# Quantised gated feed-forward with low-rank terms, token mixing and grouped convolution

A Trainium2 kernel in raw Bass, and a series of changes to it. Each change is traced through the code, then its result is given.

Four tiles of 512 tokens pass through eleven feed-forward chunks, ten of them 128 wide and the last 96 wide: PE multiplies split high and low operands into PSUM, ACT scales the quantised products into `a_buf` and `b_buf`, and the vector engine adds the low-rank products and forms the gated result. ACT and Pool split that result into `h_hi` and `h_lo`, which PE uses for the down projection; a grouped convolution and a rounded output layer follow. Quantised weights arrive through a ring of eight slots in groups 8 to 15 of `x_nat`, each with its own `q_in` semaphore. PSUM banks alternate between even and odd chunks. Nothing is scheduled automatically: every order across engines and DMA queues comes from an explicit semaphore count.

## The inputs

The reference program's inputs, by name, type and shape:

~~~text
x: float32 [64, 32, 512]
cond_128: float32 [64, 128]
fside_S_0: float32 [32]
L0_cond_W0: float32 [128, 128]
L0_cond_b0: float32 [128]
L0_cond_W1: float32 [128, 128]
L0_cond_b1: float32 [128]
L0_cond_W2: float32 [128, 8]
L0_cond_b2: float32 [8]
L0_cond_weight: float32 [8, 32, 32, 1]
L0_cond_bias_k: float32 [8, 32]
L0_ffn_gate_q: int32 [1376, 512]
L0_ffn_gate_scale: float32 [1376]
L0_ffn_gate_A: float32 [512, 32]
L0_ffn_gate_B: float32 [32, 1376]
L0_ffn_up_q: int32 [1376, 512]
L0_ffn_up_scale: float32 [1376]
L0_ffn_up_A: float32 [512, 32]
L0_ffn_up_B: float32 [32, 1376]
L0_ffn_down_q: int32 [512, 1376]
L0_ffn_down_scale: float32 [512]
L0_ffn_down_A: float32 [1376, 32]
L0_ffn_down_B: float32 [32, 512]
L1_cond_weight: float32 [32, 8, 9]
L1_cond_c_weight: float32 [32, 128]
L1_ffn_weight: float32 [512, 512]
~~~

## The kernel

This version passes the check below. Parts that the changes do not touch are left out, as marked.

~~~python
from contextlib import ExitStack
from concourse import mybir
F32 = mybir.dt.float32
F32R = mybir.dt.float32r
BF16 = mybir.dt.bfloat16
I32 = mybir.dt.int32
ACT = mybir.ActivationFunctionType
ALU = mybir.AluOpType
AX_X = mybir.AxisListType.X
AX_XY = mybir.AxisListType.XY
P = 128
B, S, H = 64, 32, 512
TOKENS = B * S
I = 1376
R = 32
EXPERTS = 8
TAPS, PAD = 9, 4
CONV_GROUPS = 4
Q_ZERO, Q_STEP, LR_SCALE = 7.5, 0.005, 0.02
FP8_MAX, AMAX_MIN = 448.0, 1e-12
HC = H // P
HALF = H // 2
IC = -(-I // P)
GROUPS = TOKENS // P
GB = P // S
TILE = 512
TILES = TOKENS // TILE
TG = TILE // P
PHASES = 16
PLACES = H // PHASES
EDGE = 2 * PAD
CG = S // CONV_GROUPS
PAIRS = CONV_GROUPS // 2
STEPS = ((4, 6, 6),) + ((8, 8),) * (TILES - 2) + ((8, 6, 2),)
RING = 8
BUFS = 3
WARM = (4, 2, 1, 6, 2)
LRC = R * I // P
MIX_BANK, BIAS_BANK = 5, 4
FIRST_BANK = (6, 3, 7, MIX_BANK)
EARLY = 6
XT = 12
CONV_BANKS = 4
LATE = GROUPS - TG
ACCUMULATED = (0, 1, 2, 3)
FUSED = (4, 5, 6, 8, 9, 12, 13)
LEAD = (4,)
BEHIND_STEP = {0: (5,), 1: (6,), 3: (8,), 4: (9,), 5: (12,), 6: (13,)}
BY_ACT = (1, 3, 4, 5, 7, 8)
ACT_BUFS = 3
BIAS_ON_PE = (14, 15)
BIAS_BY_POOL = (5, 7, 9, 11)
POOL_LAG = 3
X_MAX = GROUPS
X_REST, X_LAST, W_MAX, W_ALL = X_MAX + 1, X_MAX + 2, X_MAX + 3, X_MAX + 3 + H // P + 1
LAST_BANKS = (3, 5)
LAST_COLUMNS = TILE // 2
W_SPREAD = 5
W_EACH = 3
W_STEPS = 4
ROUND_SCALE, ROUND_MIN = 2.0 ** 20, 1.5 * 2.0 ** 14
COND_WIDTHS = (B, P, P, EXPERTS, 1, 1, EXPERTS, 1, 1)
PARTS = 4
STACKED = PARTS * EXPERTS
SPARE = 1856
COND_AT = tuple(sum(COND_WIDTHS[:n]) for n in range(len(COND_WIDTHS)))
COND_COLS = sum(COND_WIDTHS)
OB = P // S
def width(ic):
    return min(P, I - ic * P)
def build(nc, x, cond_pack, cond_w, cond_w_rest, bias_k, gate_q, up_q, gate_s, up_s,
          lr_a, lr_b, down_q, down_s, down_a, down_b, conv_w, ctx_w, fside, ffn_w,
          batch_mask, ident_in, turned, edges, ffn_turned, bias_row, lr_b_rows, out):
    with ExitStack() as ctx:
        def sb(name, shape, dt, stack=ctx):
            return stack.enter_context(nc.sbuf_tensor(name, shape, dt))
        def sem(name):
            return ctx.enter_context(nc.semaphore(name))
        ps = ctx.enter_context(nc.psum_tensor("ps", [P, 8, 512], F32))
# ... lines 80 to 99 left out
        mix = sb("mix", [P, GROUPS, P], F32)
        a_buf = sb("a_buf", [P, 2, TILE], F32)
        b_buf = sb("b_buf", [P, 2, TILE], F32)
        gate_sc = sb("gate_sc", [P, IC], F32)
# ... lines 104 to 110 left out
        up_w = sb("up_w", [P, HC * I], F32R, phase1)
        h_hi = sb("h_hi", [P, IC, TILE], F32R, phase1)
        h_lo = sb("h_lo", [P, IC, TILE], F32R, phase1)
        phase1.close()
        early = ExitStack()
# ... lines 116 to 158 left out
        phase2.close()
        def plain(ap):
            return ap.bitcast(F32)
        def slot_buffers(ap, count):
            parts = CONV_GROUPS + PAIRS
            return [ap[:, n * parts * P:(n + 1) * parts * P].rearrange("p (s q) -> p s q", q=P) for n in range(count)]
        xt = slot_buffers(xt_own[:], 3)
        for wide in (x1_hi, x1_lo):
            xt += slot_buffers(plain(wide[:]).rearrange("p c t -> p (c t)"), 2)
        xt += slot_buffers(plain(lr_b4[:]).rearrange("p m n -> p (m n)"), 3)
        for pair in (a_buf, b_buf):
            xt += slot_buffers(pair[:].rearrange("p m n -> p (m n)"), 1)
        scaled = [pair[:].rearrange("p m n -> p (m n)") for pair in (a_buf, b_buf)] + [xt_own[:, 0:2 * H]]
        above = y_buf[:].rearrange("p m n -> p (m n)").bitcast(BF16).rearrange("p (n q) -> p n q", n=2)
        above = [above[:, 0], above[:, 1], xt_own[:, 2 * H:3 * H].bitcast(BF16)]
# ... lines 174 to 189 left out
        conv_in, ctx_in = sem("conv_in"), sem("ctx_in")
        q_in = [sem(f"q_in{n}") for n in range(RING)]
        ffn_in = sem("ffn_in")
        out_done, out_added, x2_out = sem("out_done"), sem("out_added"), sem("x2_out")
# ... lines 194 to 210 left out
        aggb_mm, aggb_ready = sem("aggb_mm"), sem("aggb_ready")
        row_mm, row_ready, row_stored, row_in = sem("row_mm"), sem("row_ready"), sem("row_stored"), sem("row_in")
        ctx_mm, ctx_sum, ctx_full = sem("ctx_mm"), sem("ctx_sum"), sem("ctx_full")
        ctx_hi, ctx_ready = sem("ctx_hi"), sem("ctx_ready")
# ... lines 215 to 224 left out
        q_mm, l_mm = sem("q_mm"), sem("l_mm")
        ag_ready, au_ready = sem("ag_ready"), sem("au_ready")
        g_ready, u_ready = sem("g_ready"), sem("u_ready")
        silu_ready, h_ready = sem("silu_ready"), sem("h_ready")
        h_hi_ready, h_lo_ready = sem("h_hi_ready"), sem("h_lo_ready")
        down_mm = sem("down_mm")
        sum_ready, s4_hi_ready = sem("sum_ready"), sem("s4_hi_ready")
# ... lines 232 to 256 left out
        def slot_width(n):
            kind, ic = slots[n]
            return H if kind == "down" else HC * width(ic)
        def slot(n):
            return x_nat[:, GROUPS - RING + n % RING, 0:slot_width(n)].bitcast(I32)
        def slot_values(n):
            return slot(n).rearrange("p (m n) -> p m n", m=2) if slots[n][0] == "down" else slot(n)
        def slot_dram(n):
            kind, ic = slots[n]
            a = {"gate": gate_q, "up": up_q, "down": down_q}[kind]
            return a[:, H * ic:H * ic + slot_width(n)]
# ... lines 268 to 273 left out
        def bank(ic, n):
            return 4 * (ic % 2) + n
        split_buf = [a_buf[:, 1, :], b_buf[:, 1, :], a_buf[:, 0, :], b_buf[:, 0, :]]
        p_swap, p_sum = a_buf[:, 1, :], b_buf[:, 1, :]
        high_rows, low_rows = (slice(0, 64), slice(64, P)), (slice(64, P), slice(0, 64))
        t4 = [h_hi[:, IC - 1, :], h_lo[:, IC - 1, :]]
        steps = [(t, sum(STEPS[t][:n]), k) for t in range(TILES) for n, k in enumerate(STEPS[t])]
        last_step = [max(n for n, step in enumerate(steps) if step[0] == t) for t in range(TILES)]
        def flat(ap):
            return ap.rearrange("p f q -> p (f q)")
        def fused(g):
            return g in FUSED
        def accumulated(g):
            return g in ACCUMULATED
        def moved_by_act(g):
            return fused(g) or accumulated(g)
        def evicted_before(g, by_act):
            return sum(moved_by_act(e) == by_act for e in range(g))
# ... lines 292 to 297 left out
        def counted(n, slots_of):
            return sum(e in slots_of for e in range(n + 1))
# ... lines 300 to 307 left out
        def wait_complete(engine, n):
            if n in BIAS_BY_POOL:
                engine.wait_ge(z_pool, counted(n, BIAS_BY_POOL))
            else:
                wait_moved(engine, n)
        def slot_bias(n):
            bias = conv_bias[:, n * S:(n + 1) * S].rearrange("p (c o) -> p c o", o=CG)
            return bias.unsqueeze(1).to_broadcast([P, PHASES, CONV_GROUPS, CG])
        def slot_columns(buf, n):
            t, j = divmod(n, GB)
            return buf[:, t, :, j * S:(j + 1) * S]
        def conv_bank(n):
            return ps[:, n % CONV_BANKS, :].rearrange("p (c f o) -> p f c o", c=CONV_GROUPS, f=PHASES)
        def last_half(r):
            return ps[:, LAST_BANKS[r], r * LAST_COLUMNS:(r + 1) * LAST_COLUMNS]
        def conv_columns(n):
            return slot_columns(t_t, n).rearrange("p f (c o) -> p f c o", c=CONV_GROUPS)
        def halves(s, n):
            return s[:, n % 2, :].rearrange("p (v c r) -> p v c r", v=2, c=2)
        def part_rows(p, m, v):
            return p[(2 * m + v) * R:(2 * m + v + 1) * R]
        def out_rows(g):
            return out[g * P:(g + 1) * P, :]
        def x_tile(dram, t):
            return dram[t * TILE:(t + 1) * TILE, :].rearrange("(g p) h -> p g h", p=P)
        def mix_cells(src, q, b, g0, g1):
            cells = src[q * S:(q + 1) * S, :].rearrange("p (o g b) -> p b g o", g=GROUPS, b=GB)[:, b, g0:g1]
            blocks = mix[b * S:(b + 1) * S, g0:g1, b * S:(b + 1) * S].rearrange("p g (o q) -> p q g o", q=OB)[:, q]
            return blocks, cells
# ... lines 337 to 345 left out
                                 rows[:, at:at + PAD, of:of + PLACES - 1]).then_inc(done, 16)
        block = ctx.enter_context(nc.Block())
        @block.sync
        def _(sp):
            sp.dma_start(cond_in_sb[:], cond_pack).then_inc(cond_in, 16)
            sp.dma_start(cond_w_sb[:], cond_w).then_inc(mixw_in, 16)
            sp.dma_start(cond_w_left[:], cond_w_rest).then_inc(mixw_in, 16)
            sp.dma_start(ident[:], ident_in).then_inc(ident_loaded, 16)
            sp.dma_start(bias_k_sb[:], bias_k).then_inc(bias_k_in, 16)
            sp.dma_start(x_nat[:, 0:TG, :], x_tile(x, 0)).then_inc(x_in[0], 16)
            sp.dma_start(stage_lr_a[:].rearrange("p c m r -> p (c m r)"), lr_a).then_inc(lr_in, 16)
            def load_slot(n):
                if n >= RING:
                    sp.wait_ge(q_ready, n - RING + 1)
                sp.dma_start(slot(n), slot_dram(n)).then_inc(q_in[n % RING], 16)
            sp.dma_start(stage_lr_b[:].rearrange("p m n -> p (m n)"), lr_b).then_inc(lrb_in, 16)
            for n in range(4):
                load_slot(n)
            sp.dma_start(gate_sc[:], gate_s).then_inc(scale_in, 16)
            sp.dma_start(up_sc[:], up_s).then_inc(scale_in, 16)
            sp.dma_start(stage_ctx_w[:], ctx_w).then_inc(ctx_in, 16)
            sp.dma_start(stage_side[:], fside).then_inc(ctx_in, 16)
            sp.dma_start(stage_mask[:], batch_mask).then_inc(ctx_in, 16)
            sp.wait_ge(lrb_hi, 1)
            sp.wait_ge(lrb_ready, 1)
            sp.dma_start(lr_b_rows.rearrange("m v r (c n) -> (r c) m v n", n=LRC),
                         plain(lr_b_parts[:])).then_inc(lrb_stored, 16)
            for n in range(4, 6):
                load_slot(n)
            sp.wait_ge(lrb_stored, 16)
            for half in range(2):
                sp.dma_start(plain(lr_b4[half * 2 * R:(half + 1) * 2 * R]),
                             lr_b_rows.rearrange("m v r n -> (v r) m n")).then_inc(lrb_laid, 16)
            for n in range(6, RING):
                load_slot(n)
            sp.dma_start(down_sb[:], down_s).then_inc(down_in, 16)
            sp.dma_start(stage_down_a[:].rearrange("p c r -> p (c r)"), down_a).then_inc(down_in, 16)
            sp.dma_start(stage_down_b[:], down_b).then_inc(down_in, 16)
            sp.dma_start(conv_wt[:].rearrange("p s n -> p (s n)"), conv_w).then_inc(conv_in, 16)
            for n in range(RING, 2 * IC):
                load_slot(n)
            sp.dma_start(x_nat[:, TG:2 * TG, :], x_tile(x, 1)).then_inc(x_in[1], 16)
            for n in range(2 * IC, 3 * IC):
                load_slot(n)
            sp.wait_ge(q_ready, 3 * IC)
            for t in range(2, TILES):
                sp.dma_start(x_nat[:, t * TG:(t + 1) * TG, :], x_tile(x, t)).then_inc(x_in[t], 16)
            sp.wait_ge(zero_set, 1)
            for t in range(TILES):
                sp.dma_start(edges[t].rearrange("p (k q) -> p k q", q=P),
                             zeros[:].unsqueeze(1).to_broadcast([P, EDGE, P])).then_inc(edge_zero, 16)
            sp.wait_ge(edge_zero, TILES * 16)
            def load(n):
                t, j = divmod(n, GB)
                batch = slice(j * S, (j + 1) * S)
                if n == 0:
                    sp.wait_ge(stored, 3 * 16 * LATE)
                    sp.wait_ge(q_mm, 2 * TILES * IC)
                if n == 7:
                    sp.wait_ge(l_mm, 2 * TILES * IC)
                if n == 10:
                    sp.wait_ge(h_lo_ready, TILES * IC)
                if n >= LATE:
                    sp.wait_ge(stored_late, 3 * 16 * TG)
# ... lines 410 to 447 left out
        def _(pe):
            mm = nc.tensor.matmul
            def keep_clock(n):
                for _ in range(n):
                    mm(ps[:, 7, :], warm_ones[:, 0:P], warm_ones[:], start=True, stop=True)
# ... lines 453 to 498 left out
            def mixed_between(t, j):
                return j == TG - 1 and t + 1 < TILES
            def spread_bias():
                pe.wait_ge(ctx_ready, 2)
                pe.wait_ge(u_ready, TILES * IC)
                mm(ps[:, 3, :], ctx_pick[:], ctx_rhs[:].rearrange("p n o -> p (n o)"),
                   start=True, stop=True).then_inc(bias_mm, 1)
            def down(t, j):
                if j == 0:
                    pe.wait_ge(u_ready, t * IC + IC - 1)
                    if t == 0:
                        pe.wait_ge(down_ready, 1)
                if j >= 2:
                    pe.wait_ge(y_ready, t * TG + j - 1)
                for ic in range(IC):
                    k = width(ic)
                    if t == TILES - 1 and j == 0 and ic == 5:
                        spread_bias()
                    if j == 0:
                        pe.wait_ge(h_lo_ready, t * IC + ic + 1)
                        if t == 0:
                            pe.wait_ge(q_ready, 2 * IC + ic + 1)
                    if j > 0 and ic == (0 if mixed_between(t, j) else 4):
                        down_turn(t, j - 1)
                    if j > 0 and ic == 8:
                        down_low_rank(t, j - 1)
                    for part in (h_hi, h_lo):
                        first, end = ic == 0 and part is h_hi, ic == IC - 1 and part is h_lo
                        for m in range(2):
                            last = mm(ps[:, 4 + 2 * (j % 2) + m, 0:HALF + R], part[0:k, ic, j * P:(j + 1) * P],
                                      down_w[0:k, ic, m, :], start=first, stop=end)
                last.then_inc(down_mm, 1)
            def low_rank_a(c, part):
                return mm(ps[:, bank(0, 1), :], lr_a_w[:, c].rearrange("p m v r -> p (m v r)"), part[:, c, :],
                          start=c == 0 and part is x1_hi, stop=c == HC - 1 and part is x1_lo)
            def quantised_part(t, ic, m, c, part):
                if t == 0 and c == 0 and part is x1_hi:
                    pe.wait_ge(q_ready, 2 * ic + m + 1)
                w = (gate_w, up_w)[m]
                k = width(ic)
                last = mm(ps[0:k, bank(ic, 2 * m), :], w[:, H * ic + c * k:H * ic + (c + 1) * k], part[:, c, :],
                          start=c == 0 and part is x1_hi, stop=c == HC - 1 and part is x1_lo)
                if c == HC - 1 and part is x1_lo:
                    last.then_inc(q_mm, 1)
            def quantised_chunk(t, ic, m, c):
                quantised_part(t, ic, m, c, x1_hi)
                quantised_part(t, ic, m, c, x1_lo)
            def quantised(t, ic, m):
                for c in range(HC):
                    quantised_chunk(t, ic, m, c)
            def low_rank(t, ic, m):
                mm(ps[0:width(ic), bank(ic, 2 * m + 1), :], lr_b4[:, m, ic * P:ic * P + width(ic)], t4[m],
                   start=True, stop=True).then_inc(l_mm, 1)
            def spread(col, to, mm_sem):
                mm(to, amax[:, col:col + 1].to_broadcast([P, P]), ident[:], start=True, stop=True).then_inc(mm_sem, 1)
            def convolve(n):
                pe.wait_ge(xt_in[n % XT], 2 * 16 * (n // XT + 1))
                if n == 0:
                    pe.wait_ge(conv_in, 16)
                    pe.wait_ge(ctx_ready, 2)
                    pe.wait_ge(u_ready, TILES * IC)
                if n == 3:
                    pe.wait_ge(bias_kept, 1)
# ... lines 562 to 601 left out
            for t in range(TILES):
# ... lines 603 to 633 left out
                    down_low_rank(t - 1, TG - 1)
                    pe.wait_ge(y_ready, t * TG - 1)
                if t == 0:
                    pe.wait_ge(ag_ready, 1)
                    for c in range(HC - 1):
                        quantised_chunk(0, 2, 0, c)
                    pe.wait_ge(lrb_laid, 2 * 16)
                for m in range(2):
                    if t > 0:
                        if m == 1:
                            pe.wait_ge(y_ready, t * TG)
                        quantised(t, 1, m)
                    pe.wait_ge(t4_hi_ready, 2 * t + m + 1)
                    pe.wait_ge(t4_lo_ready, 2 * t + m + 1)
                    if t == 0 and m == 1:
                        pe.wait_ge(ctx_sum, 1)
                    low_rank(t, 0, m)
                    if t == 0 and m == 0:
                        quantised_chunk(0, 2, 0, HC - 1)
                low_rank(t, 1, 0)
                low_rank(t, 1, 1)
                for ic in range(2, IC):
                    for m in range(2):
                        pe.wait_ge((g_ready, u_ready)[m], t * IC + ic - 1)
                        if t == TILES - 1 and ic == W_SPREAD and m == 0:
                            pe.wait_ge(wmax, 1)
                            spread(W_ALL, ps[:, bank(ic, 1), 0:P], w_row_mm)
                        if t > 0 or ic > 2 or m > 0:
                            quantised(t, ic, m)
                        if t == TILES - 1 and ic == W_SPREAD and m == 0:
                            pe.wait_ge(w_steps, 1)
                        low_rank(t, ic, m)
                for j in range(TG):
                    down(t, j)
                    if t + 1 < TILES and j == TG - 2:
                        if t == 0:
                            pe.wait_ge(mix_rest, OB * GB)
                        condition(t + 1)
            for n in range(GROUPS - 1):
                convolve(n)
                if n == 0:
                    down_turn(TILES - 1, TG - 1)
                if n == 1:
                    down_low_rank(TILES - 1, TG - 1)
            def keep_clock_late(n):
                for _ in range(n):
                    mm(ps[:, 7, :], t16[:, 0, 0, :], flat(t16[:, 0, 0:TG, :]), start=True, stop=True)
            convolve_last()
            pe.wait_ge(v_ready, TG)
            keep_clock_late(1)
            pe.wait_ge(x_rest, 1)
            spread(X_REST, ps[:, 6, 0:P], x_row_mm)
            pe.wait_ge(amax_ready, GROUPS + 1)
            spread(X_LAST, ps[:, 6, P:2 * P], x_row_mm)
            keep_clock_late(4)
            def add_input(g):
                if g >= 8:
                    wait_evicted(pe, g - 8)
                mm(ps[:, g % 8, :], diag[:], x_nat[:, g, :], start=True, stop=False).then_inc(add_mm, 1)
# ... lines 693 to 718 left out
        def _(act):
            copy, activation = ACT.Copy, nc.scalar.activation
            def load_table(n, func):
                activation(stat[:, 3 + n:4 + n], ones[0:B, 0:1], func)
# ... lines 723 to 740 left out
            def split_high(t, c):
                act.wait_ge(xs_ready, t * HC + c + 1)
                activation(x1_hi[:, c, :], split_buf[c], copy).then_inc(x1_hi_ready, 1)
            def split_mixed(t):
                for c in range(HC):
                    split_high(t, c)
# ... lines 747 to 764 left out
            def spread_rest(q):
                act.wait_ge(mix_saved, 1)
                for b in range(GB):
                    activation(*mix_cells(mix_kept[:], q, b, TG, GROUPS), copy).then_inc(mix_rest, 1)
# ... lines 769 to 773 left out
            def repeated_high(t):
                for m, rows in enumerate(high_rows):
                    act.wait_ge(p_sum_ready, 2 * t + m + 1)
                    activation(t4[m][rows], p_sum[rows], copy).then_inc(t4_hi_ready, 1)
# ... lines 778 to 790 left out
            def keep_turned(t, j):
                n = t * TG + j
                act.wait_ge(turn_mm, n + 1)
                activation(t4d[:, j * P:(j + 1) * P], ps[:, 5 + 2 * (j % 2), 0:P], copy).then_inc(t4d_ready, 1)
            def h_high(t, ic):
                n = t * IC + ic
                act.wait_ge(h_ready, n + 1)
                k = width(ic)
                activation(h_hi[0:k, ic, :], a_buf[0:k, ic % 2, :], copy).then_inc(h_hi_ready, 1)
            def magnitude(n):
                wait_complete(act, n)
# ... lines 802 to 804 left out
            def conv_evict(n):
                act.wait_ge(conv_mm, n + 1)
                act.wait_ge(amax_ready, n + 1)
                activation(conv_columns(n), conv_bank(n), copy).then_inc(z_act, 1)
            def conv_evict_raw(n):
                act.wait_ge(conv_mm, n + 1)
                activation(conv_columns(n), conv_bank(n), copy).then_inc(z_raw, 1)
# ... lines 812 to 819 left out
            def unit_diagonal():
                act.wait_ge(w_steps, 6)
                activation(diag[:], ident[:], copy, scale=w_unit_inv).then_inc(diag_unit, 1)
            for t in range(TILES):
# ... lines 824 to 829 left out
                for ic in range(IC):
                    n = t * IC + ic
                    k = width(ic)
                    act.wait_ge(q_mm, 2 * n + 1)
                    if ic >= 2:
                        act.wait_ge(h_lo_ready, n - 1)
                    activation(a_buf[0:k, ic % 2, :], ps[0:k, bank(ic, 0), :], copy,
                               scale=gate_sc[0:k, ic:ic + 1]).then_inc(ag_ready, 1)
                    if ic == 0:
                        repeated_high(t)
# ... lines 840 to 842 left out
                    activation(b_buf[0:k, ic % 2, :], ps[0:k, bank(ic, 2), :], copy,
                               scale=up_sc[0:k, ic:ic + 1]).then_inc(au_ready, 1)
                    if t == 0 and ic == 2:
                        down_weights_high()
                    if ic >= 1:
                        h_high(t, ic - 1)
                    if ic == 3 and t == 0:
                        convolution_high()
                    act.wait_ge(g_ready, n + 1)
                    activation(a_buf[0:k, ic % 2, :], a_buf[0:k, ic % 2, :], ACT.Silu).then_inc(silu_ready, 1)
                    if t == 0 and 4 <= ic < 4 + OB:
                        spread_rest(ic - 4)
# ... lines 855 to 916 left out
                if g == 2 * TG:
                    scale_step(8)
                if moved_by_act(g):
                    if accumulated(g):
                        act.wait_ge(x2_out, len(ACCUMULATED) * 16)
                    act.wait_ge(ffn_mm, TG * last_step[g // TG] + g % TG + 1)
                    activation(x_nat[:, g, :], ps[:, g % 8, :], copy, scale=out_scale).then_inc(o_act, 1)
            wait_evicted(act, LATE + 1)
            act.dma_start(out_rows(LATE + 1), x_nat[:, LATE + 1, :]).then_inc(out_done, 16)
        @block.gpsimd
        def _(pool):
            nc.gpsimd.memset(att[:, 0:PARTS // 2, :], 0.0).then_inc(att_zero, 1)
            nc.gpsimd.memset(mix[:], 0.0).then_inc(mix_zero, 1)
            nc.gpsimd.memset(zeros[:], 0.0).then_inc(zero_set, 1)
            pool.wait_ge(lrb_hi, 1)
            nc.gpsimd.tensor_tensor(lr_b_parts[:, :, 1, :], stage_lr_b[:], plain(lr_b_parts[:, :, 0, :]),
                                    ALU.subtract).then_inc(lrb_ready, 1)
            pool.wait_ge(row_ready, 1)
            nc.gpsimd.dma_start(bias_row, row_sb).then_inc(row_stored, 16)
            for t in range(TILES):
                for ic in range(IC):
                    n = t * IC + ic
                    k = width(ic)
                    pool.wait_ge(h_hi_ready, n + 1)
                    nc.gpsimd.tensor_tensor(h_lo[0:k, ic, :], a_buf[0:k, ic % 2, :], plain(h_hi[0:k, ic, :]),
                                            ALU.subtract).then_inc(h_lo_ready, 1)
                    if n == 4:
                        pool.wait_ge(row_stored, 16)
                        nc.gpsimd.dma_start(agg_b[:, TILE:],
                                            bias_row.rearrange("b o -> (b o)")[TILE:].partition_broadcast(P)
                                            ).then_inc(row_in, 16)
                for j in range(TG if t + 1 < TILES else TG - 1):
                    n = t * TG + j
                    pool.wait_ge(y_ready, n + 1)
                    nc.gpsimd.tensor_tensor(x_nat[:, n, :], y_buf[:, j % 2, :], x_nat[:, n, :],
                                            ALU.add).then_inc(x2_ready, 1)
            pool.wait_ge(bias_kept, 1)
            for n in BIAS_BY_POOL:
                pool.wait_ge(z_raw, counted(n, BIAS_BY_POOL))
                nc.gpsimd.tensor_tensor(conv_columns(n), conv_columns(n), slot_bias(n), ALU.add).then_inc(z_pool, 1)
            pool.wait_ge(diag_unit, 1)
            pool.wait_ge(x_steps, 2)
            nc.gpsimd.tensor_scalar(diag[:], diag[:], x_inv, None, ALU.mult).then_inc(diag_ready, 1)
            pool.wait_ge(x2_out, len(ACCUMULATED) * 16)
            for g in ACCUMULATED:
                wait_evicted(pool, g)
                nc.gpsimd.dma_start(out_rows(g), x_nat[:, g, :], accum_op=ALU.add).then_inc(out_added, 16)
        @block.vector
        def _(dve):
            v = nc.vector
            v.memset(ones[:], 1.0).then_inc(const_set, 1)
# ... lines 968 to 974 left out
            dve.wait_ge(mixw_hi, 1)
            v.scalar_tensor_tensor(cond_w_parts[:].rearrange("k o p -> k (o p)"), plain(cond_w_hi[:]), w_sign,
                                   cond_w_left[:], ALU.mult, ALU.add).then_inc(mixw_ready, 1)
            dve.wait_ge(logit_mm, 1)
# ... lines 979 to 987 left out
            dve.wait_ge(att_hi_ready, 1)
            v.scalar_tensor_tensor(att_parts[:], plain(att_hi[:]), att_sign, ps[0:STACKED, 2, 0:B], ALU.mult,
                                   ALU.add).then_inc(att_parts_ready, 1)
            v.tensor_copy(att_t[:], ps[0:EXPERTS, 3, 0:B]).then_inc(att_ready, 1)
# ... lines 992 to 1003 left out
            def convert(n):
                dve.wait_ge(q_in[n % RING], 16 * (n // RING + 1))
                v.tensor_scalar(slot_weights(n), slot_values(n), Q_ZERO, None, ALU.subtract).then_inc(q_ready, 1)
            def split_mixed(t):
                for c in range(HC):
                    dve.wait_ge(cond_mm, t * HC + c + 1)
                    v.tensor_tensor(split_buf[c], ps[:, FIRST_BANK[c] if t == 0 else c, :], agg_b[:, t * TILE:(t + 1) * TILE],
                                    ALU.add).then_inc(xs_ready, 1)
                    if c == 0 and t == 0:
                        convert(2)
                    if c > 0:
                        split_low(t, c - 1)
                split_low(t, HC - 1)
            def split_low(t, c):
                dve.wait_ge(x1_hi_ready, t * HC + c + 1)
                v.tensor_tensor(x1_lo[:, c, :], split_buf[c], plain(x1_hi[:, c, :]),
                                ALU.subtract).then_inc(x1_lo_ready, 1)
            def add_parts(t):
                for m, rows in enumerate(high_rows):
# ... lines 1023 to 1027 left out
            dve.wait_ge(lra_hi, 1)
            v.tensor_tensor(lr_a_w[:, :, :, 1, :], stage_lr_a[:], plain(lr_a_w[:, :, :, 0, :]),
                            ALU.subtract).then_inc(lra_ready, 1)
            dve.wait_ge(aggb_ready, 1)
            split_mixed(0)
# ... lines 1033 to 1051 left out
            def down_a_low():
                dve.wait_ge(down_hi, 1)
                v.tensor_tensor(down_w[:, :, 1, HALF:], stage_down_a[:], plain(down_w[:, :, 0, HALF:]), ALU.subtract)
                dve.wait_ge(down_in, 3 * 16)
                v.tensor_scalar(down_sb[:], down_sb[:], Q_STEP, None, ALU.mult)
            def down_b_low():
                dve.wait_ge(down_hi, 2)
                for q in (1, 3):
                    rows = slice(q * S, (q + 1) * S)
                    last = v.tensor_tensor(down_b4[rows, :], stage_down_b[rows, :], plain(down_b4[rows, :]),
                                           ALU.subtract)
                last.then_inc(down_ready, 1)
            def convolution_low():
                dve.wait_ge(ctx_hi, 1)
                low = ctx_rhs[B:P].rearrange("p n o -> p (n o)")
                v.tensor_tensor(low, y_buf[B:P, 1, :], plain(low), ALU.subtract).then_inc(ctx_ready, 1)
            def down_scaled(t, j):
                n = t * TG + j
                x = 4 + 2 * (j % 2)
                dve.wait_ge(down_mm, n + 1)
                v.tensor_reduce(s_sum[:, n % 2, :], ps[:, x:x + 2, HALF:HALF + R].rearrange("p m r -> p r m"), AX_X,
                                ALU.add).then_inc(sum_ready, 1)
                if n >= 2:
                    dve.wait_ge(x2_ready, n - 1)
                v.tensor_tensor(y_buf[:, j % 2, :].rearrange("p (m n) -> p m n", m=2), ps[:, x:x + 2, 0:HALF],
                                down_sb[:].rearrange("p (m n) -> p m n", m=2), ALU.mult).then_inc(yq_ready, 1)
            def sum_low(t, j):
                n = t * TG + j
                dve.wait_ge(s4_hi_ready, n + 1)
                v.scalar_tensor_tensor(halves(s4, n)[:, 1], s_sum[:, n % 2, :].unsqueeze(1).to_broadcast([P, 2, R]),
                                       LR_SCALE, plain(halves(s4, n)[:, 0]), ALU.mult, ALU.subtract).then_inc(s4_ready, 1)
            def down_sum(t, j):
                n = t * TG + j
# ... lines 1085 to 1088 left out
            def largest_of(row_mm, rows, at, largest, steps_done):
                dve.wait_ge(row_mm, rows)
                v.tensor_reduce(largest, ps[:, at, 0:rows * P], AX_X, ALU.max).then_inc(steps_done, 1)
# ... lines 1092 to 1095 left out
            def weight_max(c):
                dve.wait_ge(ffn_in, 16)
                v.tensor_reduce(amax[:, W_MAX + c:W_MAX + c + 1], ffn_f[:, c * H:(c + 1) * H], AX_X, ALU.max,
                                apply_absolute_value=True).then_inc(wmax_part, 1)
# ... lines 1100 to 1113 left out
            def round_weight(n):
                c = n // W_STEPS
                w = ffn_f[:, c * H:(c + 1) * H]
                if n > 0:
                    dve.wait_ge(wq_step, n)
                if n % W_STEPS == 0:
                    dve.wait_ge(w_abs, c + 1)
                    v.tensor_scalar(w_m16, w_abs16, ROUND_MIN, None, ALU.max).then_inc(wq_step, 1)
                elif n % W_STEPS == 1:
                    v.scalar_tensor_tensor(w_plus, w, w_scale, w_m16, ALU.mult, ALU.add).then_inc(wq_step, 1)
                elif n % W_STEPS == 2:
                    v.tensor_tensor(w_m16, w_plus, w_m16, ALU.subtract).then_inc(wq_step, 1)
                else:
                    v.tensor_scalar(ffn_q[:, c * H:(c + 1) * H], w_m16, FP8_MAX, -FP8_MAX, ALU.min,
                                    ALU.max).then_inc(wq_step, 1)
            def add_bias(n):
                if n == 0:
                    dve.wait_ge(bias_kept, 1)
                    dve.wait_ge(q_mm, 2 * TILES * IC)
                dve.wait_ge(conv_mm, n + 1)
                v.tensor_tensor(conv_columns(n), conv_bank(n), slot_bias(n), ALU.add).then_inc(z_dve, 1)
            def largest_in_slot(n):
                if n in BIAS_ON_PE:
                    dve.wait_ge(conv_mm, n + 1)
                    v.tensor_reduce(amax[:, n:n + 1], ps[:, n % CONV_BANKS, :], AX_X, ALU.max,
                                    apply_absolute_value=True).then_inc(amax_ready, 1)
                else:
                    wait_complete(dve, n)
                    v.tensor_reduce(amax[:, n:n + 1], slot_columns(t_t, n), AX_XY, ALU.max,
                                    apply_absolute_value=True).then_inc(amax_ready, 1)
            def convert_in_chunk(ic):
                done = [EARLY + 2 * n + max(0, n - IC // 2 - 1) for n in (ic, ic + 1)]
                for n in range(*done):
                    convert(n)
            for t in range(TILES):
                if t > 0:
                    add_parts(t)
                for m, rows in enumerate(high_rows):
                    dve.wait_ge(t4_hi_ready, 2 * t + m + 1)
                    v.tensor_tensor(t4[m][low_rows[m]], p_sum[rows], plain(t4[m][rows]),
                                    ALU.subtract).then_inc(t4_lo_ready, 1)
                    if m == 0:
                        if t > 0:
                            down_sum(t - 1, TG - 1)
                        else:
                            context_sum()
                for ic in range(IC):
                    n = t * IC + ic
                    k = width(ic)
                    a, b = a_buf[0:k, ic % 2, :], b_buf[0:k, ic % 2, :]
                    if t == 0 and ic == 2:
                        context_full()
                    if t == 0 and ic == 3:
                        down_a_low()
                    if t == 0 and ic == 4:
                        down_b_low()
                    if t == 0 and ic == 5:
                        convolution_low()
                    dve.wait_ge(ag_ready, n + 1)
                    dve.wait_ge(l_mm, 2 * n + 1)
                    v.tensor_tensor(a, ps[0:k, bank(ic, 1), :], a, ALU.add).then_inc(g_ready, 1)
                    dve.wait_ge(au_ready, n + 1)
                    dve.wait_ge(l_mm, 2 * n + 2)
                    v.tensor_tensor(b, ps[0:k, bank(ic, 3), :], b, ALU.add).then_inc(u_ready, 1)
                    if t == 0 and ic < IC - 1:
                        convert_in_chunk(ic)
                    if t == TILES - 1 and ic == W_SPREAD - 1:
                        largest_of(w_row_mm, 1, bank(W_SPREAD, 1), w_max, w_steps)
                    dve.wait_ge(silu_ready, n + 1)
                    dve.wait_ge(u_ready, n + 1)
                    v.tensor_tensor(a, a, b, ALU.mult).then_inc(h_ready, 1)
                    if t == 0 and ic == IC - 1:
                        convert_in_chunk(ic)
                    if t == TILES - 1:
                        if ic in (1, 2):
                            weight_max(2 * ic - 2)
                            weight_max(2 * ic - 1)
                        if ic == 3:
                            weight_largest()
                        if ic == W_SPREAD - 1:
                            weight_scale()
                        if ic >= W_SPREAD:
                            first = W_EACH * (ic - W_SPREAD)
                            for n in range(first, min(first + W_EACH, W_STEPS * HC)):
                                round_weight(n)
                for j in range(TG):
                    down_scaled(t, j)
                    sum_low(t, j)
                    if j == 0 and t == 0:
                        dve.wait_ge(row_in, 16)
                    if j == 2 and t + 1 < TILES:
                        split_mixed(t + 1)
                    if j < TG - 1:
                        down_sum(t, j)
            down_sum(TILES - 1, TG - 1)
            n = GROUPS - 1
            dve.wait_ge(y_ready, n + 1)
            v.tensor_tensor(x_nat[:, n, :], y_buf[:, n % 2, :], x_nat[:, n, :], ALU.add).then_inc(x2_last, 1)
            for n in range(GROUPS):
                if n in bias_by_dve:
                    add_bias(n)
                if n - POOL_LAG in BIAS_BY_POOL:
                    largest_in_slot(n - POOL_LAG)
                if n > 0 and n - 1 not in BIAS_BY_POOL:
                    largest_in_slot(n - 1)
            def largest_in_half(r, col):
                dve.wait_ge(conv_half, r + 1)
                v.tensor_reduce(amax[:, col:col + 1], last_half(r), AX_X, ALU.max,
                                apply_absolute_value=True).then_inc(amax_ready, 1)
            largest_in_half(0, GROUPS - 1)
            dve.wait_ge(amax_ready, GROUPS)
            v.tensor_reduce(amax[:, X_REST:X_REST + 1], amax[:, 0:X_REST], AX_X, ALU.max).then_inc(x_rest, 1)
            largest_in_half(1, X_LAST)
# ... lines 1227 to 1240 left out
            def add_round(n, t, f0, k):
# ... lines 1242 to 1252 left out
                v.scalar_tensor_tensor(v_plus[:, n % 2, 0:k * P], flat(t_t[:, t, f0:f0 + k, :]), x_scale,
                                       m16[:, n % 2, 0:k * P], ALU.mult, ALU.add).then_inc(v_plus_ready, 1)
            def subtract(n, t, f0, k):
                dve.wait_ge(v_plus_ready, n + 1)
                if n >= BUFS:
                    dve.wait_ge(ffn_mm, TG * (n - BUFS + 1))
                q, v_sum = q_fp8[:, n % BUFS, 0:k * P], v_plus[:, n % 2, 0:k * P]
                if n in BY_ACT:
                    v.scalar_tensor_tensor(q, above[BY_ACT.index(n) % ACT_BUFS][:, 0:k * P], ROUND_MIN, v_sum,
                                           ALU.add, ALU.subtract).then_inc(q_fp8_ready, 1)
                else:
                    v.tensor_tensor(q, m16[:, n % 2, 0:k * P], v_sum, ALU.subtract).then_inc(q_fp8_ready, 1)
            def output(t):
                for g in range(t * TG, (t + 1) * TG):
# ... lines 1267 to 1272 left out
            for n, step in enumerate(steps):
# ... lines 1274 to 1276 left out
                for t in range(TILES - 2):
                    if n == last_step[t] + 2:
                        output(t)
                subtract(n, *step)
                if n == len(steps) - 2:
                    output(TILES - 2)
            output(TILES - 1)
def kernel(x, cond_128, fside_S_0, L0_cond_W0, L0_cond_b0, L0_cond_W1, L0_cond_b1, L0_cond_W2, L0_cond_b2,
# ... lines 1285 to 1295 left out
    def chunked(w):
        w = a(w).T[order].reshape(HC, P, I)
        return np.concatenate([w[:, :, ic * P:ic * P + width(ic)].transpose(1, 0, 2).reshape(P, -1)
                               for ic in range(IC)], axis=1)
    def by_chunk(w):
        w = a(w)
        w = np.concatenate([w, np.zeros((IC * P - I,) + w.shape[1:], w.dtype)])
        return w.reshape(IC, P, -1).transpose(1, 0, 2).reshape(P, -1)
    def broadcast(w, n):
        return np.broadcast_to(a(w)[None, :], (n, len(w)))
    def in_parts(values):
        return np.repeat(np.array(values, np.float32), EXPERTS)[:, None]
# ... lines 1308 to 1330 left out
    arrays = {
# ... lines 1332 to 1339 left out
        "down_a": by_chunk(L0_ffn_down_A), "down_b": np.tile(a(L0_ffn_down_B)[:, order], (4, 1)),
# ... lines 1341 to 1347 left out
    aps = [nc.dram_tensor(k, v.shape, mybir.dt.from_np(v.dtype), kind="ExternalInput").ap()
           for k, v in arrays.items()]
    out = nc.dram_tensor("out", (TOKENS, H), F32, kind="ExternalOutput").ap()
    turned = nc.dram_tensor("turned", (TILES, P, TG * H), F32, kind="Internal").ap()
    edges = nc.dram_tensor("edges", (TILES, P, TG * EDGE * PLACES), F32, kind="Internal").ap()
    ffn_turned = nc.dram_tensor("ffn_turned", (H, H), mybir.dt.bfloat16, kind="Internal").ap()
    bias_row = nc.dram_tensor("bias_row", (B, S), F32, kind="Internal").ap()
    lr_b_rows = nc.dram_tensor("lr_b_rows", (2, 2, R, I), F32, kind="Internal").ap()
# ... lines 1356 to 1361 left out
~~~

## The check

Each version is built for the chip and then run in the instruction-level simulator with its race detector on. The run must end, and the outputs must be finite and agree with the reference within bounds. A version can fail by a data race (a PSUM bank conflict among them), a semaphore race, a deadlock, NaN or inf, wrong values, a read of memory that it has not written, or a refusal by the build. The simulator fills memory that was never written with NaN and refuses most reads of bytes that still belong to an earlier tile.

## Change 1, to the kernel above

~~~diff
--- before.py
+++ after.py
@@ -366,18 +366,16 @@
             sp.dma_start(stage_ctx_w[:], ctx_w).then_inc(ctx_in, 16)
             sp.dma_start(stage_side[:], fside).then_inc(ctx_in, 16)
             sp.dma_start(stage_mask[:], batch_mask).then_inc(ctx_in, 16)
+            for n in range(4, RING):
+                load_slot(n)
             sp.wait_ge(lrb_hi, 1)
             sp.wait_ge(lrb_ready, 1)
             sp.dma_start(lr_b_rows.rearrange("m v r (c n) -> (r c) m v n", n=LRC),
                          plain(lr_b_parts[:])).then_inc(lrb_stored, 16)
-            for n in range(4, 6):
-                load_slot(n)
             sp.wait_ge(lrb_stored, 16)
             for half in range(2):
                 sp.dma_start(plain(lr_b4[half * 2 * R:(half + 1) * 2 * R]),
                              lr_b_rows.rearrange("m v r n -> (v r) m n")).then_inc(lrb_laid, 16)
-            for n in range(6, RING):
-                load_slot(n)
             sp.dma_start(down_sb[:], down_s).then_inc(down_in, 16)
             sp.dma_start(stage_down_a[:].rearrange("p c r -> p (c r)"), down_a).then_inc(down_in, 16)
             sp.dma_start(stage_down_b[:], down_b).then_inc(down_in, 16)
@@ -654,14 +652,16 @@
                 low_rank(t, 1, 1)
                 for ic in range(2, IC):
                     for m in range(2):
-                        pe.wait_ge((g_ready, u_ready)[m], t * IC + ic - 1)
+                        pe.wait_ge((ag_ready, au_ready)[m], t * IC + ic - 1)
                         if t == TILES - 1 and ic == W_SPREAD and m == 0:
                             pe.wait_ge(wmax, 1)
+                            pe.wait_ge(g_ready, t * IC + ic - 1)
                             spread(W_ALL, ps[:, bank(ic, 1), 0:P], w_row_mm)
                         if t > 0 or ic > 2 or m > 0:
                             quantised(t, ic, m)
                         if t == TILES - 1 and ic == W_SPREAD and m == 0:
                             pe.wait_ge(w_steps, 1)
+                        pe.wait_ge((g_ready, u_ready)[m], t * IC + ic - 1)
                         low_rank(t, ic, m)
                 for j in range(TG):
                     down(t, j)
~~~

The change issues load_slot for slots 4 to 7 before the lrb waits, and lets quantised start on ag_ready or au_ready with g_ready or u_ready awaited before low_rank. Two things are to be checked: whether every PSUM bank that quantised, spread and low_rank write has been read by then, and whether the x_nat bytes of slots 4 to 7 are free at the earlier loads.

`bank(ic, n)` is `4 * (ic % 2) + n`, so chunk `ic` reuses the four banks of chunk `ic - 2`. `quantised` writes offsets 0 and 2, which ACT reads before incrementing `ag_ready` and `au_ready`. A count of `t * IC + ic - 1` covers chunk `ic - 2`. `low_rank` writes offsets 1 and 3, read by the vector engine before `g_ready` and `u_ready`, and those counts are awaited directly before it. `spread` writes bank 5 in the last tile behind `g_ready` at 37, which counts chunk 3, the last reader of that bank. Every bank has been read. The new waits are implied by the old ones, since the vector engine's adds await `ag_ready` and `au_ready`, so no circle is added.

Slots 4 to 7 are `x_nat` groups 12 to 15, on their first fill: `load_slot` guards only `n >= RING`. The first `x` load goes to groups 0 to 3, and no printed line uses groups 12 to 15 before these loads. The `lrb` waits order `lr_b_parts`, `lr_b_rows` and `lr_b4`. Loads 4 to 7 are still issued once each, and `convert` awaits 16 on its own `q_in`, so the earlier issue is safe.

Verdict: it passes the check.

Result: the version passed the check.

## Change 2, on top of change 1

~~~diff
--- before.py
+++ after.py
@@ -661,7 +661,6 @@
                             quantised(t, ic, m)
                         if t == TILES - 1 and ic == W_SPREAD and m == 0:
                             pe.wait_ge(w_steps, 1)
-                        pe.wait_ge((g_ready, u_ready)[m], t * IC + ic - 1)
                         low_rank(t, ic, m)
                 for j in range(TG):
                     down(t, j)
@@ -937,10 +936,12 @@
                 for ic in range(IC):
                     n = t * IC + ic
                     k = width(ic)
-                    pool.wait_ge(h_hi_ready, n + 1)
-                    nc.gpsimd.tensor_tensor(h_lo[0:k, ic, :], a_buf[0:k, ic % 2, :], plain(h_hi[0:k, ic, :]),
-                                            ALU.subtract).then_inc(h_lo_ready, 1)
+                    if t > 0:
+                        pool.wait_ge(h_hi_ready, n + 1)
+                        nc.gpsimd.tensor_tensor(h_lo[0:k, ic, :], a_buf[0:k, ic % 2, :], plain(h_hi[0:k, ic, :]),
+                                                ALU.subtract).then_inc(h_lo_ready, 1)
                     if n == 4:
+                        pool.wait_ge(h_hi_ready, n + 1)
                         pool.wait_ge(row_stored, 16)
                         nc.gpsimd.dma_start(agg_b[:, TILE:],
                                             bias_row.rearrange("b o -> (b o)")[TILE:].partition_broadcast(P)
@@ -1141,6 +1142,11 @@
                     wait_complete(dve, n)
                     v.tensor_reduce(amax[:, n:n + 1], slot_columns(t_t, n), AX_XY, ALU.max,
                                     apply_absolute_value=True).then_inc(amax_ready, 1)
+            def h_low(ic):
+                k = width(ic)
+                dve.wait_ge(h_hi_ready, ic + 1)
+                v.tensor_tensor(h_lo[0:k, ic, :], a_buf[0:k, ic % 2, :], plain(h_hi[0:k, ic, :]),
+                                ALU.subtract).then_inc(h_lo_ready, 1)
             def convert_in_chunk(ic):
                 done = [EARLY + 2 * n + max(0, n - IC // 2 - 1) for n in (ic, ic + 1)]
                 for n in range(*done):
@@ -1175,6 +1181,8 @@
                     dve.wait_ge(au_ready, n + 1)
                     dve.wait_ge(l_mm, 2 * n + 2)
                     v.tensor_tensor(b, ps[0:k, bank(ic, 3), :], b, ALU.add).then_inc(u_ready, 1)
+                    if t == 0 and ic > 0:
+                        h_low(ic - 1)
                     if t == 0 and ic < IC - 1:
                         convert_in_chunk(ic)
                     if t == TILES - 1 and ic == W_SPREAD - 1:
@@ -1184,6 +1192,7 @@
                     v.tensor_tensor(a, a, b, ALU.mult).then_inc(h_ready, 1)
                     if t == 0 and ic == IC - 1:
                         convert_in_chunk(ic)
+                        h_low(ic)
                     if t == TILES - 1:
                         if ic in (1, 2):
                             weight_max(2 * ic - 2)
@@ -1197,10 +1206,10 @@
                             for n in range(first, min(first + W_EACH, W_STEPS * HC)):
                                 round_weight(n)
                 for j in range(TG):
+                    if j == 0 and t == 0:
+                        dve.wait_ge(row_in, 16)
                     down_scaled(t, j)
                     sum_low(t, j)
-                    if j == 0 and t == 0:
-                        dve.wait_ge(row_in, 16)
                     if j == 2 and t + 1 < TILES:
                         split_mixed(t + 1)
                     if j < TG - 1:
~~~

The change gives h_lo at t == 0 to h_low on the vector engine, moves the row_in wait before down_scaled, and drops the g_ready or u_ready wait before low_rank. Two things are to be checked: whether the vector engine has read bank(ic, 2 * m + 1) for chunk ic - 2 before low_rank writes it, and whether h_lo_ready still orders a_buf reuse across both writers.

`low_rank(t, ic, m)` writes `bank(ic, 2 * m + 1)`; for `ic = 2` and `m = 0` that is bank 1. Chunk 0 used bank 1 too, and its reader is `v.tensor_tensor(a, ps[0:k, bank(ic, 1), :], a, ALU.add).then_inc(g_ready, 1)` on the vector engine. PE now reaches `low_rank(0, 2, 0)` behind `ag_ready` at 1, which says that ACT has copied bank 0, not that the vector engine has read bank 1. PE's printed waits on the vector engine before it are `t4_lo_ready` at 2, `ctx_sum`, and `q_ready` at 5 for weights converted ahead of the chunk loop. All of those come before chunk 0's add. PE can therefore write bank 1 while the vector engine reads it. The PSUM page of the Trainium skill says that the hardware does not arbitrate such a pair: it raises an error and can corrupt the read.

`h_lo_ready` does hold. The vector engine gives 11 increments in tile 0, Pool skips that tile, and Pool's first write follows `h_hi_ready` at 12. ACT's count of `n - 1` still covers the last reader of each `a_buf` half. The unordered bank 1 access remains.

Verdict: it fails with a data race.

Result: the version failed with a data race.

~~~text
PsumBankConflict: PSUM bank conflict (core 0): PE WRITE(ps) and the earlier DVE READ(ps) both use PSUM bank 1, partitions 0-31, and nothing orders them: the earlier instruction is DVE instruction #46 and engine PE is only synchronized with DVE instructions through #45. Two engines may not access one 2048-byte PSUM bank within the same 32-partition quadrant at the same time, reads included and whether or not their bytes overlap (here partitions 0-127 on DVE and 0-127 on PE): the bank is one single-ported RAM per partition and the hardware does not arbitrate. On trn2 the NEFF runs to completion and NRT reports TRAINIUM_NC_ERROR_TYPE_PSUM_COLLISION (NRT_EXEC_COMPLETED_WITH_ERR, code 1004), a colliding read can return corrupted data and a colliding Activation or DVE write is mostly dropped; measured for every pairing of a PE write, an Activation read or write and a DVE read or write in one block, clean across quadrants and across banks. Order the two with a semaphore wait, or put them on different banks. (neuron-cc's scheduler fences such pairs, in a pass concourse does not run; Tile serializes the accesses to each PSUM bank.)
[cut]
~~~

## Change 3, on top of change 1

~~~diff
--- before.py
+++ after.py
@@ -937,10 +937,11 @@
                 for ic in range(IC):
                     n = t * IC + ic
                     k = width(ic)
-                    pool.wait_ge(h_hi_ready, n + 1)
-                    nc.gpsimd.tensor_tensor(h_lo[0:k, ic, :], a_buf[0:k, ic % 2, :], plain(h_hi[0:k, ic, :]),
-                                            ALU.subtract).then_inc(h_lo_ready, 1)
-                    if n == 4:
+                    if t > 0:
+                        pool.wait_ge(h_hi_ready, n + 1)
+                        nc.gpsimd.tensor_tensor(h_lo[0:k, ic, :], a_buf[0:k, ic % 2, :], plain(h_hi[0:k, ic, :]),
+                                                ALU.subtract).then_inc(h_lo_ready, 1)
+                    if n == 0:
                         pool.wait_ge(row_stored, 16)
                         nc.gpsimd.dma_start(agg_b[:, TILE:],
                                             bias_row.rearrange("b o -> (b o)")[TILE:].partition_broadcast(P)
@@ -1141,6 +1142,11 @@
                     wait_complete(dve, n)
                     v.tensor_reduce(amax[:, n:n + 1], slot_columns(t_t, n), AX_XY, ALU.max,
                                     apply_absolute_value=True).then_inc(amax_ready, 1)
+            def h_low(ic):
+                k = width(ic)
+                dve.wait_ge(h_hi_ready, ic + 1)
+                v.tensor_tensor(h_lo[0:k, ic, :], a_buf[0:k, ic % 2, :], plain(h_hi[0:k, ic, :]),
+                                ALU.subtract).then_inc(h_lo_ready, 1)
             def convert_in_chunk(ic):
                 done = [EARLY + 2 * n + max(0, n - IC // 2 - 1) for n in (ic, ic + 1)]
                 for n in range(*done):
@@ -1175,6 +1181,8 @@
                     dve.wait_ge(au_ready, n + 1)
                     dve.wait_ge(l_mm, 2 * n + 2)
                     v.tensor_tensor(b, ps[0:k, bank(ic, 3), :], b, ALU.add).then_inc(u_ready, 1)
+                    if t == 0 and ic > 0:
+                        h_low(ic - 1)
                     if t == 0 and ic < IC - 1:
                         convert_in_chunk(ic)
                     if t == TILES - 1 and ic == W_SPREAD - 1:
@@ -1184,6 +1192,7 @@
                     v.tensor_tensor(a, a, b, ALU.mult).then_inc(h_ready, 1)
                     if t == 0 and ic == IC - 1:
                         convert_in_chunk(ic)
+                        h_low(ic)
                     if t == TILES - 1:
                         if ic in (1, 2):
                             weight_max(2 * ic - 2)
@@ -1197,10 +1206,10 @@
                             for n in range(first, min(first + W_EACH, W_STEPS * HC)):
                                 round_weight(n)
                 for j in range(TG):
+                    if j == 0 and t == 0:
+                        dve.wait_ge(row_in, 16)
                     down_scaled(t, j)
                     sum_low(t, j)
-                    if j == 0 and t == 0:
-                        dve.wait_ge(row_in, 16)
                     if j == 2 and t + 1 < TILES:
                         split_mixed(t + 1)
                     if j < TG - 1:
~~~

The change gives h_lo at t == 0 to h_low on the vector engine, issues the agg_b load at n == 0 and moves the row_in wait before down_scaled. Two things are to be checked: whether agg_b[:, TILE:] is free for the load without an h_hi_ready wait, and whether the waits among h_low, h_high and the a_buf copies form no cycle.

The load writes `agg_b[:, TILE:]`, columns 512 to 2047, while `split_mixed(0)` reads columns 0 to 511. Its first reader is `split_mixed(1)` at `j == 2`, after `dve.wait_ge(row_in, 16)`. Its source `bias_row` is complete by `pool.wait_ge(row_stored, 16)`. `h_hi_ready` counts copies into `h_hi` and guards none of these columns, so the load may go at `n == 0`. The `row_in` wait now stands before `down_scaled(0, 0)`, and `row_in` implies `row_stored`, so the store from `row_sb` has finished before `down_scaled(0, 0)` or `sum_low(0, 0)` writes anything, whatever buffer `row_sb` lies in.

In trip `ic` ACT fills `a_buf` and `b_buf`, runs `h_high(t, ic - 1)`, then awaits `g_ready`. `h_high` needs `h_ready` at `ic`, given by the vector engine's previous trip. The vector engine makes `g_ready` and `u_ready` before `h_low(ic - 1)` awaits `h_hi_ready` at `ic`. ACT's `h_lo_ready` wait of `n - 1` needs `h_low(ic - 2)`, which ran in trip `ic - 1`. `h_low(10)` follows the product that brings `h_ready` to 11. Each wait asks for work that comes earlier in this order, so no circle forms, and Pool's `t > 0` guard leaves one writer per chunk.

Verdict: it passes the check.

Result: the version passed the check.

## Change 4, on top of change 3

~~~diff
--- before.py
+++ after.py
@@ -652,10 +652,9 @@
                 low_rank(t, 1, 1)
                 for ic in range(2, IC):
                     for m in range(2):
-                        pe.wait_ge((ag_ready, au_ready)[m], t * IC + ic - 1)
+                        pe.wait_ge((g_ready, u_ready)[m], t * IC + ic - 1)
                         if t == TILES - 1 and ic == W_SPREAD and m == 0:
                             pe.wait_ge(wmax, 1)
-                            pe.wait_ge(g_ready, t * IC + ic - 1)
                             spread(W_ALL, ps[:, bank(ic, 1), 0:P], w_row_mm)
                         if t > 0 or ic > 2 or m > 0:
                             quantised(t, ic, m)
@@ -941,7 +940,8 @@
                         pool.wait_ge(h_hi_ready, n + 1)
                         nc.gpsimd.tensor_tensor(h_lo[0:k, ic, :], a_buf[0:k, ic % 2, :], plain(h_hi[0:k, ic, :]),
                                                 ALU.subtract).then_inc(h_lo_ready, 1)
-                    if n == 0:
+                    if n == 4:
+                        pool.wait_ge(h_hi_ready, n + 1)
                         pool.wait_ge(row_stored, 16)
                         nc.gpsimd.dma_start(agg_b[:, TILE:],
                                             bias_row.rearrange("b o -> (b o)")[TILE:].partition_broadcast(P)
~~~

The change makes PE wait on g_ready or u_ready before quantised, drops the separate g_ready wait before spread, and issues the agg_b load at n == 4 behind h_hi_ready. Two things are to be checked: whether g_ready and u_ready cover the reads of every bank that quantised and spread write, and whether row_in can be reached with the pool waiting on h_hi_ready.

In the vector block the add that increments `g_ready` stands behind `dve.wait_ge(ag_ready, n + 1)`, and the one for `u_ready` behind `dve.wait_ge(au_ready, n + 1)`. PE's count of `t * IC + ic - 1` therefore covers, for chunk `ic - 2`, both ACT's read of `bank(ic, 2 * m)`, which `quantised` writes, and the vector engine's read of `bank(ic, 2 * m + 1)`. At `ic = 5`, `t = 3`, `m = 0` the wait is `g_ready` at 37, exactly the count that the dropped line asked for, so `spread` into bank 5 is covered. No circle appears: what chunk `ic - 2` needs from PE is products that PE issued before, and `largest_of` in chunk 4 follows that chunk's `g_ready` and `u_ready`.

Pool does nothing for `n` 0 to 3 and awaits `h_hi_ready` at 5 for `n == 4`. `h_high(0, 4)` supplies it in ACT's trip 5, from `h_ready` at 5. The vector engine awaits `row_in` only after all eleven chunks, so that count is reached first. Pool then passes `row_stored` and issues the load that brings `row_in` to 16, before `down_scaled(0, 0)` touches `y_buf`.

Verdict: it passes the check.

Result: the version passed the check.

## Change 5, on top of change 3

~~~diff
--- before.py
+++ after.py
@@ -376,6 +376,8 @@
             for half in range(2):
                 sp.dma_start(plain(lr_b4[half * 2 * R:(half + 1) * 2 * R]),
                              lr_b_rows.rearrange("m v r n -> (v r) m n")).then_inc(lrb_laid, 16)
+            for n in range(6, RING):
+                load_slot(n)
             sp.dma_start(down_sb[:], down_s).then_inc(down_in, 16)
             sp.dma_start(stage_down_a[:].rearrange("p c r -> p (c r)"), down_a).then_inc(down_in, 16)
             sp.dma_start(stage_down_b[:], down_b).then_inc(down_in, 16)
@@ -941,7 +943,8 @@
                         pool.wait_ge(h_hi_ready, n + 1)
                         nc.gpsimd.tensor_tensor(h_lo[0:k, ic, :], a_buf[0:k, ic % 2, :], plain(h_hi[0:k, ic, :]),
                                                 ALU.subtract).then_inc(h_lo_ready, 1)
-                    if n == 0:
+                    if n == 4:
+                        pool.wait_ge(h_hi_ready, n + 1)
                         pool.wait_ge(row_stored, 16)
                         nc.gpsimd.dma_start(agg_b[:, TILE:],
                                             bias_row.rearrange("b o -> (b o)")[TILE:].partition_broadcast(P)
~~~

The change adds a load_slot loop over slots 6 to RING - 1 after the lr_b4 loads, and issues the agg_b load at n == 4 behind h_hi_ready. Two things are to be checked: whether each q_in count that convert awaits stands for the load it needs, and whether no load_slot writes x_nat bytes that convert may be reading.

`for n in range(4, RING)` already loads slots 6 and 7 ahead of the `lrb` waits. The added loop calls `load_slot(6)` and `load_slot(7)` again. `load_slot` waits on `q_ready` only `if n >= RING`, so the repeats go out unguarded. `q_in[6]` thus reaches 16 with the first load and 32 with the repeat. `convert(6)` awaits `16 * (6 // RING + 1)`, which is 16: the first load satisfies it while the second may still be writing.

Both transfers land in `slot(6)`, `x_nat` group 14, which `convert(6)` reads in `convert_in_chunk(0)`. Nothing orders that read after the repeat's write, so the two race.

A second fault follows from the same count. `convert(14)` shares `q_in[6]` and awaits 32, which the repeat supplies without slot 14's own load, so the old bytes of slot 6 could be converted as slot 14. `convert(6)` comes first in program order, so its race is met first. The `agg_b` load at `n == 4` stays ahead of the `row_in` wait and adds no fault.

Verdict: it fails with a data race.

Result: the version failed with a data race.

~~~text
RaceCondition: Single-core race (core 0)
READ(x_nat) without proper synchronization with prior op WRITE(x_nat) that updates q_in6 to 32, but this READ only waited on q_in6 >= 16. The prior op is SDMA packets on HWDGE queue of SP (qSPDynamicHW) engines 0,1,2,3,4,5,6,7,8,9,10,11,12,13,14,15 (#24 on engine 0).
Prior Instruction I-79 :  SP DMACopy out=[dt.int32@x_nat_set+7168:[[8192, 128], [1, 512]]] in=[dt.int32@in_gate_q_set+1536:[[5504, 128], [1, 512]]] queue=qSPDynamicHW mode=Copy oob_is_err=True cce_op=AluOpType.bypass single_packet=False ant_dge_precooked=True  update:S[q_in6]+=16
[cut]
~~~

## Change 6, on top of change 3

~~~diff
--- before.py
+++ after.py
@@ -941,7 +941,8 @@
                         pool.wait_ge(h_hi_ready, n + 1)
                         nc.gpsimd.tensor_tensor(h_lo[0:k, ic, :], a_buf[0:k, ic % 2, :], plain(h_hi[0:k, ic, :]),
                                                 ALU.subtract).then_inc(h_lo_ready, 1)
-                    if n == 0:
+                    if n == 4:
+                        pool.wait_ge(h_hi_ready, n + 1)
                         pool.wait_ge(row_stored, 16)
                         nc.gpsimd.dma_start(agg_b[:, TILE:],
                                             bias_row.rearrange("b o -> (b o)")[TILE:].partition_broadcast(P)
~~~

The change moves the pool's agg_b load from n == 0 to n == 4 and puts a wait on h_hi_ready before it. Two things are to be checked: whether h_hi_ready reaches n + 1 without depending on row_in, and whether agg_b[:, TILE:] is filled before split_mixed(1) reads it and after its bytes were last used.

Pool's `pool.wait_ge(h_hi_ready, n + 1)` at `n == 4` asks for 5, and in tile 0 Pool does nothing else in the chunk loop. The fifth increment is `h_high(0, 4)`, which ACT runs in trip 5 after `h_ready` reaches 5. The vector engine gives that count at the end of its chunk 4. Its `dve.wait_ge(row_in, 16)` stands after all eleven chunks, at `j == 0` ahead of `down_scaled(0, 0)`. So `h_hi_ready` reaches 5 with no help from `row_in`; Pool then passes `row_stored`, issues the load, and `row_in` rises to 16.

The load fills `agg_b` columns 512 to 2047 from `bias_row`, which `row_stored` at 16 declares written. `split_mixed(0)` reads columns 0 to 511 and is issued ahead of the chunk loop. `split_mixed(1)` reads columns 512 to 1023 at `j == 2`, behind the `row_in` wait on the same engine, so its data has landed. Because `row_in` follows `row_stored`, the store from `row_sb` has also finished before `down_scaled(0, 0)` writes `y_buf`. Both places hold.

Verdict: it passes the check.

Result: the version passed the check.
